# Audio encoder layer: smoothing, quantised attention and gated feed-forward over 32 batches

A Trainium2 kernel in raw Bass, and a series of changes to it. Each change is traced through the code, then its result is given.

The kernel runs three stages, each in its own block of engine programs that meet only through semaphores. `prepare_weights` reduces and rounds the weights to three levels and parks the feed-forward weights in DRAM scratch. `attention_stage` pipelines 32 batches through the stages `EMBED`, `PROJECT`, `MAXIMA`, `SCORES` and `OUTPUT`, sharing the PSUM buffer `work_ps` among the uses listed in `USES`, with `filled` and `emptied` counts between them. `feed_forward_stage` pipelines normalisation, transposes, gate and up products, and the down projection in the same manner. Counts that grow with the batch index order each buffer's writers and readers.

## The inputs

The reference program's inputs, by name, type and shape:

~~~text
x: float32 [32, 128, 375]
L0_tok_W: float32 [256, 128]
L0_tok_b: float32 [256]
L0_attn_wq: float32 [256, 256]
L0_attn_bq: float32 [256]
L0_attn_wk: float32 [128, 256]
L0_attn_bk: float32 [128]
L0_attn_wv: float32 [128, 256]
L0_attn_bv: float32 [128]
L0_attn_wo: float32 [256, 256]
L0_attn_bo: float32 [256]
L0_attn_ln_g: float32 [256]
L0_attn_ln_b: float32 [256]
L0_ffn_w_gate: float32 [1024, 256]
L0_ffn_w_up: float32 [1024, 256]
L0_ffn_w_down: float32 [256, 1024]
~~~

## The kernel

This version passes the check below. Parts that the changes do not touch are left out, as marked.

~~~python
import concourse.bass as bass
from concourse import mybir
from contextlib import ExitStack
FP32 = mybir.dt.float32
BF16 = mybir.dt.bfloat16
ALU = mybir.AluOpType
ACT = mybir.ActivationFunctionType
AX = mybir.AxisListType
B, C, T = 32, 128, 375
E = 256
H, HK, D = 16, 8, 16
KV = HK * D
INNER = 1024
P = 125
TILES = T // P
HALVES = E // 128
QUADS = H // 4
STEPS = QUADS * TILES
PARTS = 3
Q_BLOCKS = (0, 0, 0, 1, 1, 2)
K_BLOCKS = (0, 1, 2, 0, 1, 0)
BLOCKS = len(Q_BLOCKS)
Q_RUNS = ((0, 0, 3), (3, 1, 2), (5, 2, 1))
K_RUNS = ((0, 3), (3, 2), (5, 1))
STACK_DMAS = len(Q_RUNS) + len(K_RUNS)
ROWS = BLOCKS * D
SHIFT_ROWS = ROWS + PARTS
HH = H // 2
NJ = INNER // 128
CHUNK = 512
ALPHA = 0.1
LN_EPS = 1e-5
MIN_AMAX = 1e-5
MAX_FACTOR = 127.0 / MIN_AMAX
MAGIC = 12582912.0
VEC = {"tok_b": (0, 256), "ln_g": (256, 512), "ln_b": (512, 768), "bo": (768, 1024), "bv": (1024, 1152)}
WQ, WK, WV, WO, WG, WU, WD = range(7)
SCORES, MAXIMA, PROJECT, EMBED, OUTPUT = 0, 1, 2, 3, -1
USES = [
    (0, "x0", PROJECT), (1, "x1", PROJECT),
    (2, "shift1", SCORES),
    (3, "back0", OUTPUT), (4, "qkv0", PROJECT), (5, "back1", OUTPUT), (6, "qkv1", PROJECT),
    (7, "back2", OUTPUT), (8, "qkv2", PROJECT), (9, "tok01", EMBED), (10, "kT", PROJECT),
    (11, "tok2", EMBED), (12, "q0T", PROJECT), (13, "q1T", PROJECT),
    (16, "shift0", MAXIMA),
    (20, "a0", OUTPUT), (21, "a1", OUTPUT), (22, "wo01", OUTPUT), (23, "wo2", OUTPUT),
]
NAME_AT = {slot: name for slot, name, _ in USES}
STAGE_OF = {name: stage for _, name, stage in USES}
def live(it, stage):
    return not isinstance(it, int) or 0 <= it + stage < B
def clear_semaphores(nc, semaphores):
    with nc.Block() as block:
        @block.sync
        def _(sp):
            for s in semaphores:
                sp.sem_clear(s)
def wait_alone(engine, semaphore, value, passed):
    engine.wait_ge(semaphore, value)
    engine.sem_inc(passed, 1)
def run_iterations(engine, iteration):
    for it in range(-EMBED, 1):
        iteration(it, it % 2)
    with engine.Fori(0, (B - EMBED - 1) // 2) as pair:
        for e in range(2):
            iteration(pair * 2 + (1 + e), (1 + e) % 2)
    for it in range(B - EMBED, B + 1):
        iteration(it, it % 2)
def prepare_weights(nc, ins, w, gu_scratch, down_scratch):
    qkv_t, wo_t, gu_t, down_t, tokw_t, vectors, qk_bias = ins
    with ExitStack() as ctx:
        sb = lambda n, s, d: ctx.enter_context(nc.sbuf_tensor(n, s, d))
        sem = lambda n: ctx.enter_context(nc.semaphore(n))
        total_ps = ctx.enter_context(nc.psum_tensor("total_ps", [128, CHUNK], FP32))
        qkv_f = sb("qkv_f", [128, HALVES, E + 2 * KV], FP32)
        wo_f = sb("wo_f", [128, HALVES, E], FP32)
        gu_f = sb("gu_f", [128, HALVES, 2 * INNER], FP32)
        down_f = sb("down_f", [128, NJ, E], FP32)
        gu_b = sb("gu_b", [128, HALVES, 2 * INNER], BF16)
        down_b = sb("down_b", [128, NJ, E], BF16)
        sums = sb("sums", [128, 7], FP32)
        inverse = sb("inverse", [128, 7], FP32)
        ones = sb("ones", [128, 128], FP32)
        loaded = [sem(f"w_loaded{i}") for i in range(4)]
        small_loaded = sem("w_small_loaded")
        ones_set = sem("w_ones_set")
        ident_zero = sem("w_ident_zero")
        constants_set = sem("w_constants_set")
        sums_ready = sem("w_sums_ready")
        ffn_saved = sem("w_ffn_saved")
        total_ready = sem("w_total_ready")
        vector_step = sem("w_vector_step")
        block = ctx.enter_context(nc.Block())
        pieces = [
            (WQ, qkv_f[:, :, 0:E], w.qkv[:, :, 0:E], E * E, 0),
            (WK, qkv_f[:, :, E:E + KV], w.qkv[:, :, E:E + KV], E * KV, 0),
            (WV, qkv_f[:, :, E + KV:E + 2 * KV], w.qkv[:, :, E + KV:E + 2 * KV], E * KV, 0),
            (WO, wo_f[:, :, :], w.wo[:, :, :], E * E, 1),
            (WG, gu_f[:, :, 0:INNER], gu_b[:, :, 0:INNER], E * INNER, 2),
# ... lines 100 to 103 left out
        def _(sp):
            sp.dma_start(qkv_f[:, :, :], qkv_t.rearrange("(h p) n -> p h n", p=128)).then_inc(loaded[0], 16)
            sp.dma_start(wo_f[:, :, :], wo_t.rearrange("(h p) n -> p h n", p=128)).then_inc(loaded[1], 16)
            sp.dma_start(gu_f[:, :, :], gu_t.rearrange("(h p) n -> p h n", p=128)).then_inc(loaded[2], 16)
            sp.dma_start(down_f[:, :, :], down_t.rearrange("(h p) n -> p h n", p=128)).then_inc(loaded[3], 16)
            sp.dma_start(w.tokw[:, :], tokw_t).then_inc(small_loaded, 16)
            sp.dma_start(w.vec[:, :], vectors.broadcast_to((P, vectors.shape[1]))).then_inc(small_loaded, 16)
            sp.dma_start(w.qk_bias[:, :], qk_bias).then_inc(small_loaded, 16)
            sp.wait_ge(vector_step, 5)
            sp.dma_start(gu_scratch, gu_b[:, :, :]).then_inc(ffn_saved, 16)
            sp.dma_start(down_scratch, down_b[:, :, :]).then_inc(ffn_saved, 16)
            sp.wait_ge(ffn_saved, 32)
            sp.wait_ge(small_loaded, 48)
        @block.gpsimd
        def _(pool):
            nc.gpsimd.memset(ones[:, :], 1.0).then_inc(ones_set, 1)
            nc.gpsimd.memset(w.ident[:, :], 0.0).then_inc(ident_zero, 1)
            nc.gpsimd.memset(w.ident16[:, :], 0.0).then_inc(ident_zero, 1)
            nc.gpsimd.memset(w.decay[:, :], 1.0 - ALPHA)
            nc.gpsimd.memset(w.unit_step[:, :], 1.0 / 127.0)
            nc.gpsimd.memset(w.power[:, :], -0.5).then_inc(constants_set, 1)
            pool.wait_ge(ident_zero, 2)
            for m in (w.ident, w.ident16):
                nc.gpsimd.affine_select(out=m[:, :], in_=m[:, :], compare_op=ALU.not_equal, fill=1.0, base=0,
                                        pattern=[[-1, 128]], channel_multiplier=1).then_inc(constants_set, 1)
            pool.wait_ge(constants_set, 3)
        @block.tensor
        def _(pe):
            pe.wait_ge(ones_set, 1)
            pe.wait_ge(sums_ready, 7)
            nc.tensor.matmul(total_ps[:, 0:7], ones[:, :], sums[:, :], start=True, stop=True).then_inc(total_ready, 1)
        @block.vector
        def _(dve):
            seen = set()
            for i, src, _, _, load in pieces:
                if load not in seen:
                    seen.add(load)
                    dve.wait_ge(loaded[load], 16)
                nc.vector.tensor_reduce(sums[:, i:i + 1], src, axis=AX.XY, op=ALU.add,
                                        apply_absolute_value=True).then_inc(sums_ready, 1)
            dve.wait_ge(total_ready, 1)
            for i, _, _, size, _ in pieces:
                last = nc.vector.tensor_scalar(w.scale[:, i:i + 1], total_ps[:, i:i + 1], 1.0 / size, MIN_AMAX,
                                               ALU.mult, ALU.max)
            last.then_inc(vector_step, 1)
            dve.wait_ge(vector_step, 1)
            nc.vector.tensor_scalar(w.step[:, :], w.scale[:, :], 1.0 / 127.0, None, ALU.mult)
            nc.vector.reciprocal(inverse[:, :], w.scale[:, :]).then_inc(vector_step, 1)
            dve.wait_ge(vector_step, 2)
            for i, src, _, _, _ in pieces:
                last = nc.vector.tensor_scalar(src, src, inverse[:, i:i + 1], MAGIC, ALU.mult, ALU.add)
            last.then_inc(vector_step, 1)
            dve.wait_ge(vector_step, 3)
            for i, src, _, _, _ in pieces:
                last = nc.vector.tensor_scalar(src, src, -MAGIC, -1.0, ALU.add, ALU.max)
            last.then_inc(vector_step, 1)
            dve.wait_ge(vector_step, 4)
            for i, src, dst, _, _ in pieces:
                last = nc.vector.tensor_scalar(dst, src, 1.0, None, ALU.min)
            last.then_inc(vector_step, 1)
            dve.wait_ge(vector_step, 5)
def attention_stage(nc, x, w, resid, k_scratch, q_scratch, shift_scratch):
    with ExitStack() as ctx:
        sb = lambda n, s, d: ctx.enter_context(nc.sbuf_tensor(n, s, d))
        semaphores = []
        def sem(name):
            semaphores.append(ctx.enter_context(nc.semaphore(name)))
            return semaphores[-1]
        vec = lambda n: w.vec[:, VEC[n][0]:VEC[n][1]]
        scores_ps = ctx.enter_context(nc.psum_tensor("scores_ps", [128, 2, 2, CHUNK], FP32))
        maxima_ps = ctx.enter_context(nc.psum_tensor("maxima_ps", [128, 2, CHUNK], FP32))
        heads_ps = ctx.enter_context(nc.psum_tensor("heads_ps", [128, CHUNK], FP32))
        work_ps = ctx.enter_context(nc.psum_tensor("work_ps", [128, CHUNK], FP32))
# ... lines 177 to 220 left out
        passed = sem("passed")
        stage_open = sem("stage_open")
        x_loaded = sem("x_loaded")
        ends_ready = sem("ends_ready")
        scanned = sem("scanned")
        average_ready = sem("average_ready")
        h_stat = sem("h_stat")
        h_centred_ready = sem("h_centred_ready")
        h_squares_ready = sem("h_squares_ready")
        h_amax_ready = sem("h_amax_ready")
        h_step = sem("h_step")
        h_scaled = sem("h_scaled")
        h_quantised = sem("h_quantised")
        split_step = [sem(f"split_step{i}") for i in range(3)]
        parts_saved = [sem(f"parts_saved{i}") for i in range(3)]
        stack_loaded = [sem(f"stack_loaded{h}") for h in range(2)]
        v_scaled = sem("v_scaled")
        v_ready = sem("v_ready")
        shift_step = [sem(f"shift_step{h}") for h in range(2)]
        shift_saved = [sem(f"shift_saved{h}") for h in range(2)]
        shift_loaded = [sem(f"shift_loaded{h}") for h in range(2)]
        inverse_ready = sem("inverse_ready")
        a_stat = sem("a_stat")
        a_centred_ready = sem("a_centred_ready")
        a_squares_ready = sem("a_squares_ready")
        a_step = sem("a_step")
        a_multiplied = sem("a_multiplied")
        a_affine = sem("a_affine")
        a_scaled = sem("a_scaled")
        u_squares_ready = sem("u_squares_ready")
        u_amax_ready = sem("u_amax_ready")
        a_quantised = sem("a_quantised")
        bias_added = sem("bias_added")
        clear_semaphores(nc, semaphores)
        block = ctx.enter_context(nc.Block())
        H_STEPS, A_STEPS, SPLIT_STEPS, SHIFT_STEPS = 2, 4, 4, 5
        tile_cols = lambda t: slice(P * t, P * (t + 1))
        def resid_tiles(b):
            return resid[:, bass.ds(b * TILES, TILES), :]
        def resid_tile(b, t, n=1):
            return resid[:, bass.ds(b * TILES + t, n), :]
        @block.sync
        def _(sp):
            sp.wait_ge(stage_open, 4)
            def save_shift(half, b, parity):
                wait_alone(sp, emptied[f"shift{half}"], b + 1, passed)
                if not isinstance(b, int) or b > 0:
                    wait_alone(sp, shift_loaded[half], b * 16, passed)
                sp.dma_start(shift_scratch[half], shift_t[half][:, :]).then_inc(shift_saved[half], 16)
                wait_alone(sp, shift_saved[half], b * 16 + 16, passed)
                sp.dma_start(q_stack[parity][ROWS:SHIFT_ROWS, HH * half:HH * (half + 1), :],
                             shift_scratch[half].rearrange("(p h) n -> p h n", p=PARTS)).then_inc(shift_loaded[half], 16)
            def save_parts(i, b):
# ... lines 274 to 285 left out
            def iteration(it, parity):
                s, m, c, d = it + SCORES, it + MAXIMA, it + PROJECT, it + EMBED
                if live(it, EMBED):
                    if not isinstance(d, int) or d > 0:
                        wait_alone(sp, scanned, d * 2, passed)
                    sp.dma_start(x_sb[:, :], x[bass.ds(d, 1)].rearrange("a c t -> (a c) t")).then_inc(x_loaded, 16)
                if live(it, SCORES):
                    save_shift(1, s, parity)
                if live(it, MAXIMA):
                    save_parts(2, m)
                    if not isinstance(m, int) or m > 1:
                        wait_alone(sp, scores_ready[STEPS - 1], m * 2 - 2, passed)
                    load_stack(1, m, 1 - parity)
                if live(it, MAXIMA):
                    save_shift(0, m, 1 - parity)
                if live(it, PROJECT):
                    if not isinstance(c, int) or c > 0:
                        for half in range(2):
                            wait_alone(sp, stack_loaded[half], c * (STACK_DMAS * 16), passed)
                    save_parts(0, c)
                    save_parts(1, c)
                    if live(it, SCORES):
                        wait_alone(sp, scores_ready[STEPS // 2 - 1], s * 2 + 2, passed)
                    wait_alone(sp, parts_saved[0], c * 16 + 16, passed)
                    load_stack(0, c, parity)
            run_iterations(sp, iteration)
        @block.tensor
        def _(pe):
            pe.wait_ge(stage_open, 4)
            def work_bank_free(name, it):
                order = [u[1] for u in USES]
                at = order.index(name)
                for back in range(1, len(order) + 1):
                    earlier = order[(at - back) % len(order)]
                    b = it - (1 if back > at else 0)
                    if live(b, STAGE_OF[earlier]):
                        pe.wait_ge(emptied[earlier], b + STAGE_OF[earlier] + 1)
                        return
# ... lines 324 to 376 left out
            def score_for_maximum(n, u, m, parity):
# ... lines 378 to 383 left out
                elif n > 0:
                    e = n - 1
                    pe.wait_ge(max_taken[e // 2], m * 8 + (4 * (e % 2) + u + 3))
                elif not isinstance(m, int) or m > 0:
                    pe.wait_ge(max_taken[STEPS // 2 - 1], m * 8 + (u - 1))
                head = 4 * q + u
                nc.tensor.matmul(maxima_ps[0:P, u % 2, 0:T], q_stack[parity][0:ROWS, head, tile_cols(t)],
                                 k_stack[parity][0:ROWS, head // 2, :], start=True, stop=True)\
                    .then_inc(max_ready[n // 2], 1)
            def scores(n, k, s, parity):
                q, t = divmod(n, TILES)
                if n % (STEPS // 2) == 0 and k == 0:
                    pe.wait_ge(shift_loaded[n // (STEPS // 2)], s * 16 + 16)
                if n > 0:
                    pe.wait_ge(probs_ready[n - 1], s * 2 + (k + 1))
                elif not isinstance(s, int) or s > 0:
                    pe.wait_ge(probs_ready[STEPS - 1], s * 2 + (k - 1))
                for g in range(2):
                    last = nc.tensor.matmul(scores_ps[0:P, k, g, 0:T], k_stack[parity][:, 2 * q + k, tile_cols(t)],
                                            q_stack[parity][:, 4 * q + 2 * k + g, :], start=True, stop=True)
                last.then_inc(scores_ready[n], 1)
            def weigh_values(n, b, parity):
                q, t = divmod(n, TILES)
# ... lines 407 to 419 left out
            def iteration(it, parity):
                s, m = it + SCORES, it + MAXIMA
                for n in range(STEPS):
                    slot(2 * n, it)
                    if live(it, MAXIMA):
                        score_for_maximum(n, 0, m, 1 - parity)
                    if live(it, SCORES):
                        scores(n, 0, s, parity)
                    if live(it, MAXIMA):
                        score_for_maximum(n, 1, m, 1 - parity)
                    if live(it, SCORES):
                        scores(n, 1, s, parity)
                    slot(2 * n + 1, it)
                    if live(it, MAXIMA):
                        score_for_maximum(n, 2, m, 1 - parity)
                    if n > 0 and live(it, SCORES):
                        weigh_values(n - 1, s, parity)
                    if n == 0 and live(it, OUTPUT):
                        weigh_values(STEPS - 1, it + OUTPUT, 1 - parity)
                    if live(it, MAXIMA):
                        score_for_maximum(n, 3, m, 1 - parity)
            run_iterations(pe, iteration)
        @block.scalar
        def _(act):
# ... lines 444 to 447 left out
            def copy_heads(q, b):
                act.wait_ge(heads_done[q], b + 1)
                if q == 0 and (not isinstance(b, int) or b > 0):
                    act.wait_ge(filled["back2"], b)
                nc.scalar.activation(heads_sb[:, q, :], heads_ps[:, 0:T], ACT.Copy).then_inc(heads_copied[q], 1)
            def empty(name, it):
# ... lines 454 to 530 left out
            def iteration(it, parity):
                for n in range(STEPS):
                    slot(2 * n, it)
                    if live(it, SCORES):
                        exps(n, 0, it + SCORES)
                    do_extras(n, 0, it)
                    slot(2 * n + 1, it)
                    if live(it, SCORES):
                        exps(n, 1, it + SCORES)
                    do_extras(n, 1, it)
            run_iterations(act, iteration)
        @block.vector
        def _(dve):
            for p in range(2):
                nc.vector.memset(k_stack[p][ROWS:SHIFT_ROWS, :, :], 1.0).then_inc(stage_open, 1)
                nc.vector.memset(values[p][:, :, :, D + 1:32], 0.0)
                nc.vector.memset(values[p][:, :, :, D:D + 1], 1.0).then_inc(stage_open, 1)
            def maximum(n, u, m):
                q, t = divmod(n, TILES)
# ... lines 550 to 555 left out
            def scan(direction, d):
                decay = w.decay[:, :].broadcast_to((C, T))
                if direction == 0:
# ... lines 559 to 561 left out
                    if not isinstance(d, int) or d > 0:
                        dve.wait_ge(average_ready, d)
                        dve.wait_ge(filled["tok2"], d)
                    dve.wait_ge(ends_ready, d + 1)
                    nc.vector.tensor_tensor_scan(average[:, :], decay, x_sb[:, :], initial=x_ends[:, 0:1],
                                                 op0=ALU.mult, op1=ALU.add).then_inc(scanned, 1)
                else:
                    nc.vector.tensor_tensor_scan(backward[:, :][:, ::-1], decay, x_sb[:, :][:, ::-1],
                                                 initial=x_ends[:, 1:2], op0=ALU.mult, op1=ALU.add).then_inc(scanned, 1)
            def embed(name, d):
                if name == "tok01" and (not isinstance(d, int) or d > 0):
# ... lines 573 to 579 left out
                if name == "tok2":
                    dve.wait_ge(emptied[name], d + 1)
                    nc.vector.tensor_scalar(h_negmean[:, :], h_sum[:, :], -1.0 / E, None, ALU.mult).then_inc(h_stat, 1)
            def take_heads(t, o):
                name = f"back{t}"
# ... lines 585 to 613 left out
            def scale_factors(small, gain, amax, scales, weight_steps, done, b):
                limit, top, inverse, factor = (small[:, small.shape[1] - 4 + i, :] for i in range(4))
                nc.vector.tensor_scalar(limit, gain, MAX_FACTOR, None, ALU.mult).then_inc(done, 1)
                nc.vector.tensor_tensor(top, gain, amax[:, :], ALU.mult).then_inc(done, 1)
                dve.wait_ge(done, b * 4 + 2)
# ... lines 619 to 652 left out
            def token_factors(_, d):
                dve.wait_ge(h_step, d * H_STEPS + H_STEPS)
                if not isinstance(d, int) or d > 0:
                    dve.wait_ge(emptied["qkv2"], d)
                scale_factors(h_small, h_small[:, 1, :], h_amax, token_scale[:, :, :], w.unit_step[0:P, :], h_scaled, d)
            extras = {
# ... lines 659 to 672 left out
            def iteration(it, parity):
                for n in range(STEPS):
                    slot(2 * n, it)
                    for u in range(4):
                        if u == 2:
                            slot(2 * n + 1, it)
                        if live(it, MAXIMA):
                            maximum(n, u, it + MAXIMA)
                        for work, which, stage in extras.get((n, u), ()):
                            if live(it, stage):
                                work(which, it + stage)
            run_iterations(dve, iteration)
        @block.gpsimd
        def _(pool):
            ts, tt = nc.gpsimd.tensor_scalar, nc.gpsimd.tensor_tensor
            half_power = w.power[:, :]
            def finish_values(m, parity):
                wait_alone(pool, emptied["qkv2"], m + 1, passed)
                if not isinstance(m, int) or m > 1:
                    wait_alone(pool, heads_done[QUADS - 1], m - 1, passed)
                heads = values[parity][:, :, :, 0:D]
                ts(heads, qkv_tokens[:, :, E + KV:E + 2 * KV].rearrange("p t (h d) -> p t h d", d=D),
                   w.scale[0:P, WV:WV + 1], 0.0, ALU.mult, ALU.add).then_inc(v_scaled, 1)
                wait_alone(pool, v_scaled, m + 1, passed)
                tt(heads, heads,
                   vec("bv").rearrange("p (h d) -> p h d", d=D).unsqueeze(1).broadcast_to((P, TILES, HK, D)),
                   ALU.add).then_inc(v_ready, 1)
            def split_shift(half, b):
                step = lambda k: b * SHIFT_STEPS + k
# ... lines 702 to 704 left out
                if not isinstance(b, int) or b > 0:
                    wait_alone(pool, filled[f"shift{half}"], b, passed)
                ts(shift_rest[:, :, :], maxima[:, :, HH * half:HH * (half + 1)], -1.0, 0.0, ALU.mult, ALU.add).then_inc(done, 1)
                wait_alone(pool, done, step(1), passed)
                ts(part(0), shift_rest[:, :, :], 1.0, 0.0, ALU.mult, ALU.add).then_inc(done, 1)
                wait_alone(pool, done, step(2), passed)
                tt(shift_rest[:, :, :], shift_rest[:, :, :], part(0), ALU.subtract).then_inc(done, 1)
                wait_alone(pool, done, step(3), passed)
                ts(part(1), shift_rest[:, :, :], 1.0, 0.0, ALU.mult, ALU.add).then_inc(done, 1)
                wait_alone(pool, done, step(4), passed)
                tt(part(2), shift_rest[:, :, :], part(1), ALU.subtract).then_inc(done, 1)
            def split_parts(i, b):
# ... lines 717 to 719 left out
                if not isinstance(b, int) or b > 0:
                    wait_alone(pool, parts_saved[i], b * 16, passed)
                ts(parts[:, i, 0, :], channels[:, i, :], 1.0, 0.0, ALU.mult, ALU.add).then_inc(split_step[i], 1)
                wait_alone(pool, split_step[i], step(1), passed)
                tt(channels[:, i, :], channels[:, i, :], parts[:, i, 0, :], ALU.subtract).then_inc(split_step[i], 1)
                wait_alone(pool, split_step[i], step(2), passed)
                ts(parts[:, i, 1, :], channels[:, i, :], 1.0, 0.0, ALU.mult, ALU.add).then_inc(split_step[i], 1)
                wait_alone(pool, split_step[i], step(3), passed)
                tt(parts[:, i, 2, :], channels[:, i, :], parts[:, i, 1, :], ALU.subtract).then_inc(split_step[i], 1)
# ... lines 729 to 739 left out
            def gain_of_norm(o):
                wait_alone(pool, a_squares_ready, o * TILES + TILES, passed)
                ts(a_small[:, 0, :], a_squares[:, :], 1.0 / E, LN_EPS, ALU.mult, ALU.add).then_inc(a_step, 1)
                pool.wait_ge(a_step, o * A_STEPS + 1)
                tt(a_small[:, 1, :], a_small[:, 0, :], half_power, ALU.pow).then_inc(a_step, 1)
# ... lines 745 to 748 left out
            def gain_of_heads(o):
                wait_alone(pool, u_squares_ready, o * TILES + TILES, passed)
                ts(a_small[:, 2, :], u_squares[:, :], 1.0 / E, LN_EPS, ALU.mult, ALU.add).then_inc(a_step, 1)
                pool.wait_ge(a_step, o * A_STEPS + 3)
                tt(a_small[:, 3, :], a_small[:, 2, :], half_power, ALU.pow).then_inc(a_step, 1)
# ... lines 754 to 758 left out
            def iteration(it, parity):
                o, s, m, c, d = it + OUTPUT, it + SCORES, it + MAXIMA, it + PROJECT, it + EMBED
                if live(it, SCORES):
                    split_shift(1, s)
                if live(it, MAXIMA):
                    finish_values(m, 1 - parity)
                    split_parts(2, m)
                if live(it, EMBED):
                    pool.wait_ge(scanned, d * 2 + 2)
                    tt(average[:, :], average[:, :], backward[:, :], ALU.add).then_inc(average_ready, 1)
                if live(it, OUTPUT):
                    tt(resid_tiles(o), resid_tiles(o), vec("bo").unsqueeze(1).broadcast_to((P, TILES, E)),
                       ALU.add).then_inc(bias_added, 1)
                    gain_of_norm(o)
                if live(it, PROJECT):
                    split_parts(0, c)
                if live(it, OUTPUT):
                    add_norm_bias(o)
                if live(it, MAXIMA):
                    split_shift(0, m)
                if live(it, PROJECT):
                    split_parts(1, c)
                if live(it, OUTPUT):
                    gain_of_heads(o)
                    quantise_heads(o)
                if live(it, EMBED):
                    gain_of_tokens(d)
                    quantise_tokens(d)
            run_iterations(pool, iteration)
def feed_forward_stage(nc, w, resid, gu_scratch, down_scratch, out):
    with ExitStack() as ctx:
        sb = lambda n, s, d: ctx.enter_context(nc.sbuf_tensor(n, s, d))
        semaphores = []
        def sem(name):
            semaphores.append(ctx.enter_context(nc.semaphore(name)))
            return semaphores[-1]
        gate_up_ps = ctx.enter_context(nc.psum_tensor("gate_up_ps", [128, 2, 2, CHUNK], FP32))
        turned_ps = ctx.enter_context(nc.psum_tensor("turned_ps", [128, 2, CHUNK], FP32))
        x_ps = ctx.enter_context(nc.psum_tensor("x_ps", [128, CHUNK], FP32))
        down_ps = ctx.enter_context(nc.psum_tensor("down_ps", [128, CHUNK], FP32))
# ... lines 799 to 842 left out
        saved = sem("f_saved")
        clear_semaphores(nc, semaphores)
        block = ctx.enter_context(nc.Block())
        FINISH, GATE, TURN, NORM = -1, 0, 1, 2
# ... lines 847 to 858 left out
        def finishing(t, it):
            return (it, 0) if t == 2 else (it - 1, t + 1)
        @block.sync
        def _(sp):
            def iteration(it, parity):
                if live(it, FINISH):
                    b = it + FINISH
                    wait_alone(sp, result_ready, b * TILES + TILES, passed)
                    sp.dma_start(out[bass.ds(b, 1)].rearrange("a (t p) e -> p (a t) e", p=P), result[:, :, :])\
                        .then_inc(saved, 16)
            sp.dma_start(gu[:, :, :], gu_scratch).then_inc(weights_loaded, 16)
            sp.dma_start(down_w[:, :, :], down_scratch).then_inc(weights_loaded, 16)
            run(sp, iteration)
            sp.wait_ge(saved, 16 * B)
        @block.tensor
        def _(pe):
            def gate_up(b, t, c, parity):
                if c == 0 and t == 0:
                    pe.wait_ge(x_copied, b * 2 + 2)
                before = 2 * t + c - 1
                if t > 0 or later(b):
                    pe.wait_ge(silu_ready, b * 6 + before)
                    pe.wait_ge(product_ready, b * 6 + before)
                for which in range(2):
                    for half in range(HALVES):
                        c0 = which * INNER + c * CHUNK
                        last = nc.tensor.matmul(gate_up_ps[0:P, c, which, :], x_ints_t[parity][:, half, tile_cols(t)],
                                                gu[:, half, c0:c0 + CHUNK], start=(half == 0), stop=(half == HALVES - 1))
                last.then_inc(gate_up_ready, 1)
            def turn_product(b, t):
                pe.wait_ge(product_quantised, b * TILES + (t + 1))
                if t > 0 or later(b):
                    pe.wait_ge(copied, b * TILES + t)
                for i in range(2):
                    for j in range(NJ // 2):
                        c0 = 128 * (NJ // 2 * i + j)
                        last = nc.tensor.transpose(turned_ps[:, i, P * j:P * (j + 1)], product_ints[:, t, c0:c0 + 128],
                                                   w.ident[0:P, 0:P])
                last.then_inc(turned, 1)
            def down(b, t):
                pe.wait_ge(copied, b * TILES + (t + 1))
                if t > 0 or later(b):
                    pe.wait_ge(result_ready, b * TILES + t)
                for j in range(NJ):
                    last = nc.tensor.matmul(down_ps[0:P, 0:E], product_t[:, j, :], down_w[:, j, :],
                                            start=(j == 0), stop=(j == NJ - 1))
                last.then_inc(down_ready, 1)
            def turn_x(half, b):
                if half == 0:
                    pe.wait_ge(x_quantised, b + 1)
                    if later(b):
                        pe.wait_ge(x_copied, b * 2)
                else:
                    pe.wait_ge(x_copied, b * 2 + 1)
                for t in range(TILES):
                    last = nc.tensor.transpose(x_ps[:, tile_cols(t)], x_ints[:, t, 128 * half:128 * (half + 1)],
                                               w.ident[0:P, 0:P])
                last.then_inc(x_turned, 1)
            def iteration(it, parity):
                for t in range(TILES):
                    fb, ft = finishing(t, it)
                    if live(fb, 0):
                        turn_product(fb, ft)
                    if t == TILES - 1 and live(it, TURN):
                        turn_x(0, it + TURN)
                    if live(it, GATE):
                        gate_up(it, t, 0, parity)
                    if live(it, GATE):
                        gate_up(it, t, 1, parity)
                    if t == TILES - 1 and live(it, TURN):
                        turn_x(1, it + TURN)
                    if live(fb, 0):
                        down(fb, ft)
            pe.wait_ge(weights_loaded, 32)
            run(pe, iteration)
        @block.scalar
        def _(act):
            def gate(b, t, c, parity):
                act.wait_ge(gate_up_ready, b * 6 + (2 * t + c + 1))
                if c == 0 and t == 0:
                    act.wait_ge(scales_ready, b + 1)
                if t > 0 or later(b):
                    act.wait_ge(product_ready, b * 6 + (2 * t + c - 1))
                nc.scalar.activation(silu[:, c, :], gate_up_ps[0:P, c, 0, :], ACT.Silu,
                                     scale=gate_up_scale[parity][:, 0, t:t + 1]).then_inc(silu_ready, 1)
            def copy_turned(b, t):
                act.wait_ge(turned, b * TILES + (t + 1))
                if t > 0 or later(b):
                    act.wait_ge(down_ready, b * TILES + t)
                nc.scalar.activation(product_t[:, :, :].rearrange("p (i j) n -> p i (j n)", i=2),
                                     turned_ps[:, :, 0:P * NJ // 2], ACT.Copy, bias=-MAGIC).then_inc(copied, 1)
            def copy_x(half, b, parity):
                act.wait_ge(x_turned, b * 2 + (half + 1))
                nc.scalar.activation(x_ints_t[parity][:, half, :], x_ps[:, 0:T], ACT.Copy, bias=-MAGIC)\
                    .then_inc(x_copied, 1)
# ... lines 954 to 968 left out
                else:
                    act.wait_ge(centred_ready, b + 1)
                    for i in range(TILES):
                        last = nc.scalar.activation(junk[1][:, i, :], x_centred[:, i, :], ACT.Square,
                                                    accum_out=x_squares[:, i:i + 1])
                    last.then_inc(squares_ready, 1)
            def iteration(it, parity):
                for t in range(TILES):
                    fb, ft = finishing(t, it)
                    if live(fb, 0):
                        copy_turned(fb, ft)
                    if t == TILES - 1 and live(it, TURN):
                        copy_x(0, it + TURN, 1 - parity)
                    if live(it, GATE):
                        gate(it, t, 0, parity)
                    if live(it, GATE):
                        gate(it, t, 1, parity)
                    if t == TILES - 1 and live(it, TURN):
                        copy_x(1, it + TURN, 1 - parity)
                    if live(it, NORM):
                        norm(t, it + NORM)
            run(act, iteration)
        @block.vector
        def _(dve):
            def multiply(b, t, c, parity):
                dve.wait_ge(silu_ready, b * 6 + (2 * t + c + 1))
                if c == 0 and t == 0:
                    dve.wait_ge(scales_ready, b + 1)
                if c == 0 and later(b):
                    dve.wait_ge(product_quantised, b * TILES + (t - 2))
                nc.vector.scalar_tensor_tensor(
# ... lines 1000 to 1005 left out
                nc.vector.tensor_reduce(product_amax[:, col], product[:, t, :], axis=AX.X, op=ALU.max,
                                        apply_absolute_value=True).then_inc(product_amax_ready, 1)
                dve.wait_ge(product_amax_ready, b * TILES + (t + 1))
                nc.vector.reciprocal(product_small[:, 0, col], product_amax[:, col]).then_inc(product_step, 1)
                nc.vector.tensor_scalar(down_scale[:, col], product_amax[:, col], MIN_AMAX, w.step[0:P, WD:WD + 1],
                                        ALU.max, ALU.mult)
                dve.wait_ge(product_step, b * 6 + (2 * t + 1))
                nc.vector.tensor_scalar(product_small[:, 1, col], product_small[:, 0, col], 127.0, MAX_FACTOR,
                                        ALU.mult, ALU.min).then_inc(product_step, 1)
            def finish(b, t):
                dve.wait_ge(down_ready, b * TILES + (t + 1))
                if t == 0 and later(b):
                    dve.wait_ge(saved, b * 16)
                nc.vector.scalar_tensor_tensor(out=result[:, t, :], in0=down_ps[0:P, 0:E], scalar=down_scale[:, t:t + 1],
                                               in1=resid_tile(b, t), op0=ALU.mult, op1=ALU.add).then_inc(result_ready, 1)
            def norm(t, b):
                if t == 0:
                    dve.wait_ge(sum_ready, b + 1)
                    if later(b):
                        dve.wait_ge(centred_ready, b)
                    nc.vector.tensor_scalar(x_negmean[:, :], x_sum[:, :], -1.0 / E, None, ALU.mult).then_inc(negmean_ready, 1)
                elif t == 1:
                    dve.wait_ge(centred_ready, b + 1)
# ... lines 1029 to 1031 left out
                    nc.vector.reciprocal(x_small[:, 4, :], x_amax[:, :]).then_inc(amax_ready, 1)
            def scale_x(b, parity):
                limit, top, inverse, factor = (x_small[:, i, :] for i in range(2, 6))
                gain = x_small[:, 1, :]
                dve.wait_ge(x_step, b * 2 + 2)
                nc.vector.tensor_tensor(top, gain, x_amax[:, :], ALU.mult).then_inc(top_ready, 1)
                nc.vector.tensor_scalar(limit, gain, MAX_FACTOR, None, ALU.mult).then_inc(factor_ready, 1)
                dve.wait_ge(factor_ready, b * 2 + 1)
                nc.vector.scalar_tensor_tensor(out=factor, in0=inverse, scalar=127.0, in1=limit,
                                               op0=ALU.mult, op1=ALU.min).then_inc(factor_ready, 1)
                dve.wait_ge(top_ready, b + 1)
                if not isinstance(b, int) or b > 1:
                    dve.wait_ge(silu_ready, (b - 1) * 6)
                nc.vector.scalar_tensor_tensor(
                    out=gate_up_scale[parity][:, :, :], in0=top.unsqueeze(1).broadcast_to((P, 2, TILES)), scalar=MIN_AMAX,
                    in1=w.step[0:P, WG:WU + 1].unsqueeze(2).broadcast_to((P, 2, TILES)), op0=ALU.max, op1=ALU.mult)\
                    .then_inc(scales_ready, 1)
            def iteration(it, parity):
                for t in range(TILES):
                    fb, ft = finishing(t, it)
                    if live(it, GATE):
                        multiply(it, t, 0, parity)
                        multiply(it, t, 1, parity)
                    if live(fb, 0):
                        finish(fb, ft)
                    if live(it, GATE):
                        largest(it, t)
                    if live(it, NORM):
                        norm(t, it + NORM)
                    if t == 0 and live(it, TURN):
                        scale_x(it + TURN, 1 - parity)
            run(dve, iteration)
        @block.gpsimd
        def _(pool):
            ts, tt = nc.gpsimd.tensor_scalar, nc.gpsimd.tensor_tensor
            def quantise_product(b, t):
                wait_alone(pool, product_step, b * 6 + (2 * t + 2), passed)
                if later(b):
                    wait_alone(pool, turned, b * TILES + (t - 2), passed)
                ts(product_ints[:, t, :], product[:, t, :], product_small[:, 1, t:t + 1], MAGIC, ALU.mult, ALU.add)\
                    .then_inc(product_quantised, 1)
            def gain_of_x(b):
                wait_alone(pool, squares_ready, b + 1, passed)
                ts(x_small[:, 0, :], x_squares[:, :], 1.0 / E, LN_EPS, ALU.mult, ALU.add).then_inc(x_step, 1)
                pool.wait_ge(x_step, b * 2 + 1)
                tt(x_small[:, 1, :], x_small[:, 0, :], w.power[:, :], ALU.pow).then_inc(x_step, 1)
# ... lines 1078 to 1084 left out
            def iteration(it, parity):
                for t in range(TILES):
                    if live(it, GATE):
                        quantise_product(it, t)
                    if t == 0 and live(it, TURN):
                        quantise_x(it + TURN)
                if live(it, NORM):
                    gain_of_x(it + NORM)
# ... lines 1093 to 1095 left out
def audio_tower_kernel(nc, x, tokw_t, qkv_t, wo_t, gu_t, down_t, vectors, qk_bias, out):
    w = Weights()
    k_scratch = nc.dram_tensor("k_scratch", (PARTS, D, HK, T), BF16, kind="Internal").ap()
    q_scratch = nc.dram_tensor("q_scratch", (2, PARTS, E // 2, T), BF16, kind="Internal").ap()
    shift_scratch = nc.dram_tensor("shift_scratch", (2, PARTS * HH, T), BF16, kind="Internal").ap()
    gu_scratch = nc.dram_tensor("gu_scratch", (128, HALVES, 2 * INNER), BF16, kind="Internal").ap()
    down_scratch = nc.dram_tensor("down_scratch", (128, NJ, E), BF16, kind="Internal").ap()
    with ExitStack() as ctx:
        sb = lambda n, s, d: ctx.enter_context(nc.sbuf_tensor(n, s, d))
# ... lines 1105 to 1120 left out
def kernel(**inputs):
# ... lines 1122 to 1139 left out
    args = [nc.dram_tensor(n, v.shape, mybir.dt.from_np(v.dtype), kind="ExternalInput").ap() for n, v in arrays.items()]
    out = nc.dram_tensor("out", (B, T, E), FP32, kind="ExternalOutput").ap()
# ... lines 1142 to 1145 left out
~~~

## The check

Each version is built for the chip and then run in the instruction-level simulator with its race detector on. The run must end, and the outputs must be finite and agree with the reference within bounds. A version can fail by a data race (a PSUM bank conflict among them), a semaphore race, a deadlock, NaN or inf, wrong values, a read of memory that it has not written, or a refusal by the build. The simulator fills memory that was never written with NaN and refuses most reads of bytes that still belong to an earlier tile.

## Change 1, to the kernel above

This one passes the check and is taken as given; a later change starts from it.

~~~diff
--- before.py
+++ after.py
@@ -251,7 +251,6 @@
         u_amax_ready = sem("u_amax_ready")
         a_quantised = sem("a_quantised")
         bias_added = sem("bias_added")
-        clear_semaphores(nc, semaphores)
         block = ctx.enter_context(nc.Block())
         H_STEPS, A_STEPS, SPLIT_STEPS, SHIFT_STEPS = 2, 4, 4, 5
         tile_cols = lambda t: slice(P * t, P * (t + 1))
@@ -261,7 +260,6 @@
             return resid[:, bass.ds(b * TILES + t, n), :]
         @block.sync
         def _(sp):
-            sp.wait_ge(stage_open, 4)
             def save_shift(half, b, parity):
                 wait_alone(sp, emptied[f"shift{half}"], b + 1, passed)
                 if not isinstance(b, int) or b > 0:
@@ -917,16 +915,14 @@
             def iteration(it, parity):
                 for t in range(TILES):
                     fb, ft = finishing(t, it)
+                    if live(it, GATE):
+                        gate_up(it, t, 0, parity)
                     if live(fb, 0):
                         turn_product(fb, ft)
-                    if t == TILES - 1 and live(it, TURN):
-                        turn_x(0, it + TURN)
-                    if live(it, GATE):
-                        gate_up(it, t, 0, parity)
                     if live(it, GATE):
                         gate_up(it, t, 1, parity)
-                    if t == TILES - 1 and live(it, TURN):
-                        turn_x(1, it + TURN)
+                    if t > 0 and live(it, TURN):
+                        turn_x(t - 1, it + TURN)
                     if live(fb, 0):
                         down(fb, ft)
             pe.wait_ge(weights_loaded, 32)
@@ -975,16 +971,14 @@
             def iteration(it, parity):
                 for t in range(TILES):
                     fb, ft = finishing(t, it)
+                    if live(it, GATE):
+                        gate(it, t, 0, parity)
                     if live(fb, 0):
                         copy_turned(fb, ft)
-                    if t == TILES - 1 and live(it, TURN):
-                        copy_x(0, it + TURN, 1 - parity)
-                    if live(it, GATE):
-                        gate(it, t, 0, parity)
                     if live(it, GATE):
                         gate(it, t, 1, parity)
-                    if t == TILES - 1 and live(it, TURN):
-                        copy_x(1, it + TURN, 1 - parity)
+                    if t > 0 and live(it, TURN):
+                        copy_x(t - 1, it + TURN, 1 - parity)
                     if live(it, NORM):
                         norm(t, it + NORM)
             run(act, iteration)
~~~

## Change 2, on top of change 1

~~~diff
--- before.py
+++ after.py
@@ -251,6 +251,7 @@
         u_amax_ready = sem("u_amax_ready")
         a_quantised = sem("a_quantised")
         bias_added = sem("bias_added")
+        clear_semaphores(nc, semaphores)
         block = ctx.enter_context(nc.Block())
         H_STEPS, A_STEPS, SPLIT_STEPS, SHIFT_STEPS = 2, 4, 4, 5
         tile_cols = lambda t: slice(P * t, P * (t + 1))
@@ -260,6 +261,7 @@
             return resid[:, bass.ds(b * TILES + t, n), :]
         @block.sync
         def _(sp):
+            sp.wait_ge(stage_open, 4)
             def save_shift(half, b, parity):
                 wait_alone(sp, emptied[f"shift{half}"], b + 1, passed)
                 if not isinstance(b, int) or b > 0:
~~~

The change puts back the `clear_semaphores` call before the attention stage's block and the sync engine's opening wait for `stage_open` to reach 4. Two things are to be checked: whether the clears finish before any engine of that block increments or waits on those semaphores, and whether the vector engine's memsets of `k_stack` and `values` bring `stage_open` to 4 without needing anything from the sync engine.

`clear_semaphores(nc, semaphores)` stands after `bias_added = sem("bias_added")`, when `sem` has appended the attention semaphores to the list. Its own `nc.Block()` holds one program, sync's loop of `sp.sem_clear(s)`, and the attention block is entered on the following line. Block boundaries order engines here: the vector engine's `scan` reads `w.decay`, which Pool's memset in `prepare_weights` writes, yet `constants_set` is awaited by Pool alone and Pool's attention program starts by waiting for `scanned`, so no semaphore orders the two in the passing kernel. The Trainium skill's page "PSUM — Partial Sum Buffer" says semaphore operations execute on the sequencer itself. The clears are therefore done before any attention engine increments or waits.

The vector program opens with `for p in range(2)`. Each pass issues three memsets, two of them with `.then_inc(stage_open, 1)`, so 2 × 2 = 4 increments, the value awaited. This loop is the first statement of the program, ahead of any vector wait. Sync holds back its first load of `x_sb` until then, and the scans that need that load come later in the vector program. No circle forms.

Verdict: it passes the check.

Result: the version passed the check.

## Change 3, on top of change 2

~~~diff
--- before.py
+++ after.py
@@ -311,7 +311,6 @@
             run_iterations(sp, iteration)
         @block.tensor
         def _(pe):
-            pe.wait_ge(stage_open, 4)
             def work_bank_free(name, it):
                 order = [u[1] for u in USES]
                 at = order.index(name)
@@ -394,6 +393,8 @@
                 q, t = divmod(n, TILES)
                 if n % (STEPS // 2) == 0 and k == 0:
                     pe.wait_ge(shift_loaded[n // (STEPS // 2)], s * 16 + 16)
+                if isinstance(s, int) and s == 0 and n == 0:
+                    pe.wait_ge(stage_open, 4)
                 if n > 0:
                     pe.wait_ge(probs_ready[n - 1], s * 2 + (k + 1))
                 elif not isinstance(s, int) or s > 0:
~~~

The change moves the tensor engine's `stage_open` wait from the start of its attention program into `scores`, under a guard for batch 0 and step 0. Two things are to be checked: whether no earlier tensor instruction reads the parts of `k_stack` and `values` that the vector engine's memsets write, and whether the guard holds, with `s` a Python integer, before the first `scores` matmul.

`ROWS` is 6 × 16 = 96 and `SHIFT_ROWS` is 99, so the memsets fill rows 96 to 98 of `k_stack` and columns from `D` up of `values`. `score_for_maximum`, live from `it` = -1, takes `k_stack[parity][0:ROWS, head // 2, :]`, which stops at row 95. `scores` takes `k_stack[parity][:, 2 * q + k, tile_cols(t)]`, all 99 rows. `finish_values` waits on `heads_done` before it refills `values`, so their reader is the head weighting. `weigh_values` is called for `n > 0` with `SCORES` live, or with `OUTPUT` live, where `it` is at least 1. Its first call therefore follows the first `scores`.

`run_iterations` begins with `for it in range(-EMBED, 1)`, the Python integers -3 to 0. `SCORES` is 0, so the first live call has `s` = 0 as an integer, at `n` = 0. The guard holds, and its wait stands above both matmuls. Count 4 covers both values of `p`, so this wait also serves the later iterations, where the guard is false. The vector memsets precede every vector wait, which leaves nothing to close a circle.

Verdict: it passes the check.

Result: the version passed the check.

## Change 4, on top of change 2

~~~diff
--- before.py
+++ after.py
@@ -1008,6 +1008,12 @@
                 dve.wait_ge(product_step, b * 6 + (2 * t + 1))
                 nc.vector.tensor_scalar(product_small[:, 1, col], product_small[:, 0, col], 127.0, MAX_FACTOR,
                                         ALU.mult, ALU.min).then_inc(product_step, 1)
+            def copy_turned(b, t):
+                dve.wait_ge(turned[1], b * TILES + (t + 1))
+                if t > 0 or later(b):
+                    dve.wait_ge(down_ready, b * TILES + t)
+                nc.vector.tensor_scalar(product_t[:, NJ // 2:NJ, :].rearrange("p j n -> p (j n)"),
+                                        turned_ps[:, 1, 0:P * NJ // 2], -MAGIC, None, ALU.add).then_inc(copied[1], 1)
             def finish(b, t):
                 dve.wait_ge(down_ready, b * TILES + (t + 1))
                 if t == 0 and later(b):
@@ -1043,6 +1049,8 @@
                     in1=w.step[0:P, WG:WU + 1].unsqueeze(2).broadcast_to((P, 2, TILES)), op0=ALU.max, op1=ALU.mult)\
                     .then_inc(scales_ready, 1)
             def iteration(it, parity):
+                if live(it, TURN):
+                    scale_x(it + TURN, 1 - parity)
                 for t in range(TILES):
                     fb, ft = finishing(t, it)
                     if live(it, GATE):
~~~

The change defines a vector-engine `copy_turned` in the feed-forward stage and adds a `scale_x` call at the head of that engine's iteration, leaving the call at `t == 0` in place. Two things are to be checked: whether the definition's `turned[1]` and `copied[1]` agree with those semaphores wherever it runs, and whether the counts on `top_ready`, `factor_ready` and `scales_ready` match `scale_x`'s runs per batch.

The vector `iteration` calls `scale_x`, `multiply`, `finish`, `largest` and `norm`; `copy_turned` appears in the vector program only as a `def`. Python evaluates `turned[1]` and `copied[1]` when the body runs, so the mismatch with `.then_inc(turned, 1)`, where `turned` is one semaphore, emits nothing.

`TURN` is 1, so at `it` = -1 batch 0 runs `scale_x` at the head and again at `t == 0`. The head call writes `top`, which is `x_small[:, 3, :]`, waits for `top_ready` at 1, then reads `top` into `gate_up_scale` and increments `scales_ready`. `multiply`, which waits on `scales_ready`, is not live; `norm(0, 1)` waits on `sum_ready` and `centred_ready`. The second call waits for `x_step` at 2, already met, and its first operation writes `top`. Nothing orders that write behind the earlier read of `x_small`. The Trainium skill's page "VectorE: DVE Perf Modes" calls the pause between DVE operations no data-visibility fence. This is a data race.

The doubled counts are a second fault: `factor_ready` reaches 4, so batch 1's wait for 3 passes early. The write to `top` comes first.

Verdict: it fails with a data race.

Result: the version failed with a data race.

~~~text
RaceCondition: Single-core race (core 0)
WRITE(f_x_small) without proper synchronization with prior op READ(f_x_small) which is DVE instruction #2802, but this WRITE is only synchronized with DVE instructions through #2800.
Prior Instruction I-6769 : DVE TensorScalarPtr wait:S[f_top_ready]>=1 out=[dt.float32@f_gate_up_scale0_set:[[6, 125], [1, 6]]] in=[dt.float32@f_x_small_set+9:[[18, 125], [0, 2], [1, 3]], 0.00001, dt.float32@w_step_set+4:[[7, 125], [1, 2], [0, 3]]] op0=AluOpType.max reverse0=False op1=AluOpType.mult reverse1=False apply_transpose=False is_tensor_scalar_addr=False is_scalar_tensor_tensor=True is_tensor_tensor_scan=False negate_second_output=False  update:S[f_scales_ready]++1
[cut]
~~~
